# A change to a kernel

A Trainium2 kernel in raw Bass. Each change is traced through the code before it is run; then its result is given, and at the end why.

## The inputs

From the reference program:

~~~python
kernel_name = 'mk_flamingo_gated_d4_seqx_r8_b2ec23'
~~~

The reference program's inputs, by name, type and shape:

~~~text
x: float32 [16, 56, 256]
ctx_512: float32 [16, 1500, 64]
g_xattn: float32 [4]
g_ffn: float32 [4]
L0_xattn_Wq: float32 [256, 256]
L0_xattn_Wkv_expand: float32 [512, 64]
L0_xattn_Wout: float32 [256, 256]
L0_ffn_gate_w: float32 [64, 256]
L0_ffn_e_bias: float32 [64]
L0_ffn_w1: float32 [64, 128, 256]
L0_ffn_w2: float32 [64, 256, 128]
L0_ffn_shared_up_w: float32 [512, 256]
L0_ffn_shared_down_w: float32 [256, 512]
L1_xattn_Wq: float32 [2048, 256]
L1_xattn_w_kc_q: float32 [16, 128, 192]
L1_xattn_w_kc_kv: float32 [16, 128, 64]
L1_xattn_W_qr: float32 [16, 192, 64]
L1_xattn_W_kr: float32 [16, 64, 64]
L1_xattn_Wo: float32 [256, 2048]
L1_ffn_w_gate: float32 [1024, 256]
L1_ffn_w_up: float32 [1024, 256]
L1_ffn_w_down: float32 [256, 1024]
L1_ffn_ln_weight: float32 [1024]
L2_xattn_Wq: float32 [2048, 256]
L2_xattn_w_kc_q: float32 [16, 128, 192]
L2_xattn_w_kc_kv: float32 [16, 128, 64]
L2_xattn_W_qr: float32 [16, 192, 64]
L2_xattn_W_kr: float32 [16, 64, 64]
L2_xattn_Wo: float32 [256, 2048]
L2_ffn_gate_w: float32 [16, 256]
L2_ffn_w_gate: float32 [16, 176, 256]
L2_ffn_w_up: float32 [16, 176, 256]
L2_ffn_w_down: float32 [16, 256, 176]
L3_xattn_Wq: float32 [2048, 256]
L3_xattn_w_kc_q: float32 [16, 128, 192]
L3_xattn_w_kc_kv: float32 [16, 128, 64]
L3_xattn_W_qr: float32 [16, 192, 64]
L3_xattn_W_kr: float32 [16, 64, 64]
L3_xattn_Wo: float32 [256, 2048]
L3_ffn_rms_weight: float32 [256]
L3_ffn_router_w: float32 [256, 8]
L3_ffn_w_gate: float32 [8, 256, 128]
L3_ffn_w_up: float32 [8, 256, 128]
L3_ffn_w_down: float32 [8, 128, 256]
L3_ffn_sw_gate: float32 [256, 128]
L3_ffn_sw_up: float32 [256, 128]
L3_ffn_sw_down: float32 [128, 256]
~~~

## The kernel

This version passes the check below. Parts that the changes do not touch are left out, as marked.

~~~python
from itertools import count
import numpy as np
import concourse.bass as bass
from concourse import mybir
F32, F32R, BF16 = mybir.dt.float32, mybir.dt.float32r, mybir.dt.bfloat16
ALU = mybir.AluOpType
ACT = mybir.ActivationFunctionType
AX = mybir.AxisListType
P = 128
B, S, D = 16, 56, 256
T = B * S
NT = T // P
KD = D // P
HT = T // 2
L, DC = 1500, 64
NL, LP = 12, 125
H = 16
K1 = 128
DQ, DQH = 192, 96
# ... lines 20 to 24 left out
NS0, NG = NB0 - E0, E0 // 8
# ... lines 26 to 33 left out
    def __init__(self, nc, name, events, after=None):
        self.sem = after.sem if after else nc.alloc_semaphore(name)
# ... lines 36 to 38 left out
    def at(self, *event):
        return self.sem, self.value[event]
class Own:
    def __init__(self, nc, name):
        self.sem, self.value = nc.alloc_semaphore(name), 0
# ... lines 44 to 56 left out
    def sem(self, *load):
        return self.sems[self.slot[load]]
    def at(self, *load):
        return self.sems[self.slot[load]], self.value[load]
class Memory:
    def __init__(self, nc):
        self.nc, self.at, self.end, self.n = nc, (nc.sbuf_base + 31) // 32 * 32, nc.sbuf_usable_end, 0
# ... lines 64 to 70 left out
def rope_tables(length, dim):
# ... lines 72 to 74 left out
    return np.repeat(np.sin(angle), 2, axis=-1).astype(f), np.repeat(np.cos(angle), 2, axis=-1).astype(f)
def constants():
# ... lines 77 to 80 left out
    sin, cos = rope_tables(L, DC)
    signed = sin.copy()
    signed[:, :DC // 2] *= -1
    c["cos_k"] = cos.reshape(LP, NL * DC)
    c["sin_k"] = signed.reshape(LP, NL * DC)
    sin, cos = rope_tables(S, DQ)
    halves = [cos[:, :DQH], sin[:, :DQH], cos[:, DQH:], sin[:, DQH:]]
# ... lines 88 to 92 left out
    c["blockdiag"] = bd
    bd = np.zeros((64, NT, P), f)
    for n in range(2 * NT):
        bd[[n, 32 + n], n // 2] = 1
    c["blockdiag2"] = bd
    slot = np.tile((np.arange(CAP0) - CAP0 // 2).astype(f), (P, 1))
    c["slots"] = np.concatenate([slot, slot.T[np.arange(P) % CAP0, 0:1]], 1).astype(f)
    return c
def fold_order(layer, nbuf):
    pairs = H // 2
    steps = [[("fload", layer, p) for p in range(max(nbuf - 1, 1))]]
    for p in range(pairs):
        ahead = [("fload", layer, p + nbuf - 1)] if nbuf > 1 and p + nbuf - 1 < pairs else []
        behind = [("fload", layer, p + 1)] if nbuf == 1 and p + 1 < pairs else []
        steps.append(ahead + [("fu", layer, p)])
        if layer == 2:
            steps.append([("fm", layer, p)] + behind)
        else:
            steps += [[("fm", layer, p)], [("fg", layer, p)], [("fa", layer, p)] + behind]
    return steps
def context_order():
    steps = [[("cload", b) for b in range(4)], [("crot", 0)], [("cadd", 0), ("cload", 4)], [("crot", 1)], [("cadd", 1)]]
    for b in range(B):
        first = [("cstore", b - 1)] if b > 0 else []
        first += [("cload", b + 5)] if b + 5 < B else []
        first += [("crot", b + 2)] if b + 2 < B else []
        last = [("cadd", b + 2)] if b + 2 < B else []
        steps += [first + [("cturn", b, 0)], [], last, [("cturn", b, 1)], []]
    return steps + [[("cstore", B - 1)]]
def expert_order(blocks, side):
    slots = [(n, c) for n in range(blocks) for c in range(2)]
    order, free = [("fetch", n) for n in range(4)] + [("split", 0), ("split", 1), ("route", 0)], FFN_FREE[2 if blocks == NB2 else 3]
    side = list(side)
    for k in range(len(slots) + 4):
        if k < len(slots):
            n, c = slots[k]
            if c == 0 and 4 <= n + 3 < blocks:
                order.append(("fetch", n + 3))
            order.append(("up", n, c))
        if k in (0, 2):
            order.append(("route", 1 + k // 2))
            if k == 2:
                order += [("gload", n) for n in range(free, free + 3)]
        for x in {2: (), 3: (0,), 4: (1, 2)}.get(k, (k - 2,)):
            if 0 <= x < len(slots):
                n, c = slots[x]
                order.append(("gate", n, c))
                order += [("gload", n + 3)] if c == 1 and free <= n < blocks - 3 else []
        if k >= 4:
            order.append(("down", *slots[k - 4]))
            if slots[k - 4] == (blocks - 1, 0):
                order += [t for step in side for t in step]
                side = []
                order.append(("back", 0))
        if k < len(slots):
            n, c = slots[k]
            if side and k >= 2:
                order += side.pop(0)
            if c == 1 and n + 2 < blocks:
                order.append(("split", n + 2))
    return order + [("back", 1)] + ([("make", mt, 0) for mt in range(4, H // 2)] if blocks == NB2 else [])
def folding_ahead():
    pairs, steps = H // 2, []
    more = lambda part, p: [(part, 1, p + FOLD_BUFS[1])] if p + FOLD_BUFS[1] < pairs else []
    for p in range(pairs + 2):
        steps += [[("fu", 1, p)] + more("fload_r", p), [("fm", 1, p)] + more("fload_m", p)] if p < pairs else []
        steps += [[("fg", 1, p - 1)]] if 0 <= p - 1 < pairs else []
        steps += [[("fa", 1, p - 2)] + more("fload_a", p - 2)] if p >= 2 else []
    return steps
def sparse_order(side, last):
    order = [("fetch", n) for n in range(NS0)] + [("logits", 0), ("logits", 1), ("split", 0), ("split", 1)]
    slots, side, last = [(n, c) for n in range(NS0) for c in range(2)], list(side), list(last)
    for k in range(len(slots) + 3):
        if k < len(slots):
# ... lines 167 to 173 stand in the diff
            order.append(("gate", *slots[k - 1]))
        if k >= 3:
# ... lines 176 to 184 stand in the diff
        pick = lambda q: [("pick", q)] + ([("pload", q + 3)] if q + 3 < E0 // 2 else [])
        steps = [([("gsl", 0)] if g == 0 else []) + [("ups", g)], pick(q) if g > 0 else [],
                 [("comb", q - 1)] if g > 0 else [], ([("disp", g + 1, 0)] if more else []) + st(0) + ([("gturn", 0)] if g == 0 else []),
                 [("downs", q), ("downs", q + 1)], ([] if g > 0 else pick(0)) + pick(q + 1) + st(1), [("comb", q)],
                 ([("disp", g + 1, 1)] if more else []) + st(2), [("downs", q + 2), ("downs", q + 3)],
                 pick(q + 2), [("comb", q + 1)] + st(3),
                 [("gsl", g + 1)] if more else [], pick(q + 3), [("comb", q + 2)] + ([("gturn", g + 1)] if more else [])]
        for n, step in enumerate(steps):
            order += step
            if n == 6:
                order += [("wload", e) for e in range(8 * g + 12, min(8 * g + 16, E0))]
            if n == 13:
                order += [("wload", e) for e in range(8 * g + 16, min(8 * g + 20, E0))]
            if (g, n) in ((NG - 2, 0), (NG - 1, 0)):
                order += [(part, 1, g - 4) for part in FOLD_LOADS]
            if side:
                order += side.pop(0)
                if not side:
                    order += [(part, 1, p) for p in range(2) for part in FOLD_LOADS]
            elif g == NG - 1:
                order += last.pop(0)
    assert not side
    order += [("comb", E0 // 2 - 1), ("ot", 0), ("ot", 1)]
    for folds, tasks in TAIL:
        for _ in range(folds):
            order += last.pop(0)
        order += tasks
    assert not last
    return order
def core_order(merged):
    units = [(j, c) for j in range(NT) for c in range(3)]
    makes = [("make", 0, mt, 1) for mt in range(H // 2)] if merged else []
    order = [("queries", 0, n) for n in range(6)]
    order += makes[:2]
    for j in range(NT):
        order.append(("max_tile", 0, j))
        order += makes[{0: 2, 1: 3, 2: 4, 3: 5, 4: 6, 6: 7}[j]:][:1] if makes and j != 5 else []
    order += [("queries", 1, n) for n in range(4)]
    order += [("max_total", 0), ("max_spread", 0)]
    for b in range(B):
        todo = list(units) if b + 1 < B else []
        if b + 2 < B:
            order.append(("load_keys", b + 2))
        if b + 1 < B:
            order.append(("load_keys2", b + 1))
        for phase in range(2):
            for n in range(7):
                if n > 0:
                    order.append(("scores", b, 6 * phase + n - 1))
                if (phase, n) == (0, 3) and b + 1 < B:
                    order += [("queries", b + 1, 4), ("queries", b + 1, 5)]
                for _ in range(1 + (n + phase + 1) % 2 if todo else 0):
                    order.append(("max", b + 1, *todo.pop(0)))
            if phase == 0:
                order.append(("add", b, 3))
            elif b + 1 < B:
                order.append(("max_total", b + 1))
            if phase == 1 and b + 2 < B:
                order += [("queries", b + 2, n) for n in (2, 3)]
            for n in range(6):
                k = 6 * phase + n - 1
                if k >= 0:
                    order.append(("values", b, k))
                elif b > 0:
                    order.append(("values", b - 1, NL - 1))
                if (phase, n) == (0, 1) and b > 0:
                    order.append(("total", b - 1))
                if (phase, n) == (0, 5) and b + 2 < B:
                    order += [("queries", b + 2, n) for n in (0, 1)]
                if (phase, n) == (1, 2):
                    order += [("div", b - 1)] if b > 0 else []
                    order.append(("add", b, 9))
                    order += [("total", b)] if b == B - 1 else []
                if (phase, n) == (1, 3) and b + 1 < B:
# ... lines 259 to 262 left out
    order = [("scores", 0), ("scores", 1), ("soft", 0), ("soft", 1), ("scores", 2), ("sum", 0)]
# ... lines 264 to 271 left out
def bit_order(fold):
    order, fold = [("qin", 0), ("in", 0), ("qin", 1), ("in", 1), ("qin", 2)], list(fold)
    for k in range(NT + 5):
# ... lines 275 to 278 left out
        for _ in range(2):
            if fold:
                order += fold.pop(0)
# ... lines 282 to 307 left out
def upper_uses(order, f):
    out = []
    for t in order:
# ... lines 311 to 314 left out
        elif t[0] == "route" and f == 0 and t[1] == 5:
            out.append(("pos",))
        elif t[0] in ("disp", "gsl", "gturn", "ups", "downs"):
# ... lines 318 to 320 left out
        elif t[0] == "route" and t[1] == (7 if f == 0 else 2):
            out += [("turn_gates", a) for a in range(2)]
        elif t[0] in ("fu", "fm", "fg", "fa", "cturn", "in", "ynorm"):
# ... lines 324 to 336 left out
def build(nc, io, out, steps=8):
# ... lines 338 to 358 left out
    Y = mem.take("Y", [P, NT, D], F32)
# ... lines 360 to 371 left out
    def at(where):
        mem.at = where
# ... lines 374 to 479 left out
    ffn = {f: {} for f in (0, 2, 3)}
    m = ffn[0]
    at(norm_at)
    m["YtL"] = mem.take("YtL", [P, NT, D], F32R)
    at(folded_at)
    m["YtH"] = mem.take("YtH", [P, NT, D], F32R)
# ... lines 486 to 522 left out
    for name, d in (("WS", F32), ("WH", F32R), ("WL", F32R)):
        m[name] = [mem.take(name, [P, 512], d) for _ in range(NS0)]
# ... lines 525 to 530 left out
    m["EW"] = [mem.take("EW", [P, 512], F32) for _ in range(3 * NS0)]
# ... lines 532 to 535 left out
    cos, sin = mem.take("cos_k", [P, NL * DC], F32), mem.take("sin_k", [P, NL * DC], F32)
# ... lines 537 to 549 left out
    m["GT"] = mem.take("slots_turned", [E0, T], BF16)
    SS = nc.dram_tensor("slots_scratch", (E0, T), BF16, kind="Internal").ap()
# ... lines 552 to 557 left out
    for f in (2, 3):
        n_exp, top_n = {2: (E2, TOP2), 3: (E3, TOP3)}[f]
        m = ffn[f]
# ... lines 561 to 581 left out
        m["GT"] = mem.take("GT", [P, T], F32)
# ... lines 583 to 588 left out
    tiles = range(NT)
    rounds = [(r, i) for r in range(8) for i in tiles]
    turns = [(r, i) for r in (0, 1, 2, 4, 5, 6, 8) for i in tiles]
# ... lines 592 to 601 left out
    def flag(name, events, after=None):
# ... lines 603 to 605 left out
    met = count(1)
# ... lines 607 to 641 left out
    out_tiles = [(n, i) for n in range(4) for i in tiles]
# ... lines 643 to 654 left out
    gt_turned, gt_set = flag("gt_turned", gt_halves), flag("gt_set", gt_halves)
# ... lines 656 to 662 left out
    hh_set, hl_set, downed = (flag(n, per_ffn("gate")) for n in ("hh_set", "hl_set", "downed"))
# ... lines 664 to 667 left out
    tokens_high, tokens_low = flag("tokens_high", [(i,) for i in tiles]), flag("tokens_low", [(i,) for i in tiles])
    slot_of_set, w4_set = flag("slot_of_set", once), flag("w_pairs_set", once)
    st_set = flag("st_set", by_part)
    picked_in, xd_set = flag("picked_in", done(FFN[0], "disp")), flag("xd_set", done(FFN[0], "disp"))
# ... lines 672 to 698 left out
    sq_set, ms_set, rms_set, z_set = (flag("", [(i,) for i in tiles], x) for x in (ss_set, c_set, turned_set, xq_set))
# ... lines 700 to 711 left out
    wq_out = one("", 3, after=masks_in)
    eb_in, tri_in, rope_k_in = one("", after=v0_in), one("", after=wq_out), one("", 2, after=fold0_a)
    ss_out = one("", after=tri_in)
# ... lines 715 to 729 left out
    def upper_free(f, use):
        kind, key = use[0], use[1:]
# ... lines 732 to 734 left out
        if kind == "turn_gates" or kind == "back":
            return {"turn_gates": gt_set, "back": x_back}[kind].at(f, *key)
        if kind == "ynorm":
            return yl_set.at({0: 2, 1: 4, 2: 6}[f], *key)
        if kind in ("disp", "gsl", "gturn", "ups", "downs"):
            return {"disp": xd_set, "gsl": gg_set, "gturn": gs_set, "ups": h2_set, "downs": ydl_set}[kind].at(*key)
# ... lines 741 to 743 left out
    for f, order in ((0, FFN[0]), (1, FFN1), (2, FFN[2]), (3, FFN[3])):
# ... lines 745 to 768 left out
    def turned_keys(b, g, odd, row):
        return kt[b % 2][row:row + DC, 6 * g * LP:6 * (g + 1) * LP].rearrange("p (j k l) -> p j k l", k=2, l=LP)[:, :, odd, :]
# ... lines 771 to 778 left out
    def sp_fold_part(e, part, n, p):
        src = lambda name: io[f"a{n}_{name}"][:, 2 * p:2 * p + 2]
# ... lines 781 to 798 left out
    def sp_fold(e, n, p):
        src = lambda name: io[f"a{n}_{name}"][:, 2 * p:2 * p + 2]
# ... lines 801 to 811 left out
        if q >= 0:
            e.wait_ge(*fa_made.at(n, q))
        e.dma_start(buf["wq"][:, :, :], src("Wq")).then_inc(fold_a.sem(n, p), 16)
        e.dma_start(buf["wc"][:, :, :, :], src("WcT")).then_inc(fold_a.sem(n, p), 16)
    def sp_attention(e, n):
        if n == 2:
            sp_keys(e, n, 0)
        if n > 0:
            if n != 2:
                sp_keys2(e, n, 0)
                sp_keys(e, n, 1)
        if n == 2:
            e.dma_start(rope[:, :, :], io["rope_q"]).then_inc(rope_q_in.sem(), 16)
        if n == 2:
            stage_end(e, next(met))
        if n > 0:
            if n == 2:
                sp_keys2(e, n, 0)
            e.dma_start(bd[:, :], io["blockdiag"][0:NT]).then_inc(bd_in.sem(n), 16)
            if n == 2:
                sp_keys(e, n, 1)
            for t in CORES[n]:
                if t[0] == "load_keys":
                    sp_keys(e, n, t[1])
                elif t[0] == "load_keys2":
                    sp_keys2(e, n, t[1])
        stage_end(e, next(met))
        if n == 0:
            e.dma_start(ffn[0]["GW"][:, :, :], io["f0_gate"]).then_inc(gate_in.sem(0), 16)
            for k in range(NS0):
                e.dma_start(ffn[0]["WS"][k][:, :], io["f0_w"][k]).then_inc(ws_in.sem(0, k), 16)
            e.dma_start(ffn[0]["slots"][:, :], io["slots"]).then_inc(slots_in.sem(), 16)
            for k in range(3):
                e.dma_start(WQ[k], rounded[k][:, :]).then_inc(wq_out.sem(), 16)
        if n in (2, 3):
            e.dma_start(ffn[n]["GW"][:, :, :], io[f"f{n}_gate"]).then_inc(gate_in.sem(n), 16)
            if n == 3:
                e.dma_start(ffn[3]["rw"][:, :],
                            io["f3_rms"].rearrange("(a n) -> a n", a=1).broadcast_to([P, D])).then_inc(rms_in_w.sem(), 16)
            for k in range(4):
                e.dma_start(ffn[n]["WS"][k][:, :], io[f"f{n}_w"][k]).then_inc(ws_in.sem(n, k), 16)
        if n == 1:
            for k in range(3):
                e.dma_start(qs[k][:, :], WQ[k]).then_inc(wq_in.sem(k), 16)
        stage_end(e, next(met))
    def gate_rows(f, x):
        if f == 3:
            return (slice(0, P // 2), x), (slice(P // 2, P), x)
        first = x * P // I2
        cut = min((first + 1) * I2 - x * P, P)
        if cut == P:
            return (slice(0, P // 2), first), (slice(P // 2, P), first)
        return (slice(0, cut), first), (slice(cut, P), first + 1)
    def sp_experts(e, f):
        m = ffn[f]
        for kind, *t in FFN[f]:
            if kind == "fetch" and t[0] >= 4:
                n = t[0]
                e.wait_ge(*wh_set.at(f, n - 4))
                e.wait_ge(*wl_set.at(f, n - 4))
                e.dma_start(m["WS"][n % 4][:, :], io[f"f{f}_w"][n]).then_inc(ws_in.sem(f, n), 16)
            elif kind == "gload":
                n, = t
                x = n - FFN_FREE[f]
                if x == 0:
                    e.wait_ge(*gt_set.at(f, 1))
                    e.dma_start(GS[f - 2, 0:(E2 if f == 2 else E3), :], m["GT"][0:(E2 if f == 2 else E3), :]).then_inc(gs_out.sem(f), 16)
                    e.wait_ge(*gs_out.at(f))
                if x >= 3:
                    e.wait_ge(*gated.at(f, n - 3, 1))
                for rows, one_gate in gate_rows(f, x):
                    e.dma_start(m["GB"][x % 3][rows, :],
                                GS[f - 2, one_gate:one_gate + 1, :].broadcast_to([rows.stop - rows.start, T])).then_inc(gb_in.sem(f, n), 16)
# ... lines 885 to 892 stand in the diff
                for odd in range(2):
                    e.dma_start(m["PB"][q % 3][odd * CAP0:(odd + 1) * CAP0, :],
                                SS[2 * q + odd:2 * q + odd + 1, :].broadcast_to([CAP0, T])).then_inc(pb_in.sem(q), 16)
            elif kind == "wload":
                x, = t
                k = x % 4
                if x < 4:
                    e.wait_ge(*wh_set.at(f, k))
                    e.wait_ge(*wl_set.at(f, k))
                elif x < 12:
                    e.wait_ge(*downed.at(f, k, 1))
                else:
                    e.wait_ge(*sunk.at((x - 12) // 2))
                e.dma_start(m["EW"][x % 12][:, :], io["f0_w"][NS0 + x]).then_inc(ew_in.sem(x), 16)
# ... lines 907 to 919 stand in the diff
                            io["ctx"][b].rearrange("(p j) d -> p (j d)", j=NL)).then_inc(raw_in.sem(b), 16)
            elif kind == "cstore":
                b = t[0]
                e.wait_ge(*kl_set.at(b, 1))
                e.dma_start(KT[b], kt[b % 2][:, :].bitcast(F32)).then_inc(kt_out.sem(b), 16)
            elif kind == "fload":
                sp_fold(e, *t)
            elif kind in FOLD_LOADS:
                sp_fold_part(e, kind, *t)
        if f in (0, 2):
            e.wait_ge(*(fa_made.at(1, H // 2 - 1) if f == 0 else downed.at(2, NB2 - 1, 1)))
            sp_keys(e, f + 1, 0)
        stage_end(e, next(met))
    def sp_bits(e):
        e.dma_start(lw[:, :], io["f1_ln"].rearrange("(a n) -> a n", a=1).broadcast_to([P, I1])).then_inc(ln_in.sem(), 16)
        begun = False
        for kind, *t in FFN1:
            if kind == "fload":
                sp_fold(e, *t)
            elif not begun:
                begun = True
                for g in range(4):
                    hs = slice(4 * g, 4 * g + 4)
                    e.dma_start(Wq2[g // 2][:, 4 * (g % 2):4 * (g % 2) + 4, :], io["a2_Wq"][:, hs, :]).then_inc(heads_in.sem(g), 16)
                    e.dma_start(Wc2[:, hs, :], io["a2_Wc"][:, hs, :]).then_inc(heads_in.sem(g), 16)
        stage_end(e, next(met))
    def quarter(tile, r):
        return tile[32 * r:32 * r + 16, :, :].rearrange("k (a o) n -> k a o n", o=2)
    def heads_of(name, r):
        return io[name].rearrange("k (a r o) n -> k a r o n", r=4, o=2)[:, :, r]
    def sync_program(e):
        e.dma_start(ident[:, :], io["ident"]).then_inc(ident_in.sem(), 16)
        e.dma_start(X[:, :, :], io["x"].rearrange("b s d -> (b s) d").rearrange("(i p) d -> p i d", p=P)).then_inc(x_in.sem(), 16)
        e.dma_start(gates[:, 0:4], io["g_xattn"].rearrange("(a n) -> a n", a=1).broadcast_to([P, 4])).then_inc(g_in.sem(), 16)
        e.dma_start(gates[:, 4:8], io["g_ffn"].rearrange("(a n) -> a n", a=1).broadcast_to([P, 4])).then_inc(g_in.sem(), 16)
        for tile, name in ((Wq0, "a0_Wq"), (Wk0, "a0_Wk")):
            for r in range(4):
                e.dma_start(quarter(tile, r), heads_of(name, r)).then_inc(fold0_a.sem(), 16)
        e.dma_start(V0[:, :, :], io["ctx"][:, 0:S, :].rearrange("b l d -> l b d")).then_inc(v0_in.sem(), 16)
        e.dma_start(mtf[:, :], io["mask_t"]).then_inc(masks_in.sem(), 16)
        e.wait_ge(*fold0_m.at())
        e.wait_ge(*fold0_a.at())
        for k, name in enumerate(("f1_gate", "f1_up", "f1_down")):
            e.dma_start(raws[k][:, :], io[name]).then_inc(wraw_in.sem(k), 16)
        stage_end(e, next(met))
        for n in range(4):
            sp_attention(e, n)
            if n == 1:
                sp_bits(e)
            else:
                sp_experts(e, n)
        e.dma_start(out.rearrange("b s d -> (b s) d").rearrange("(i p) d -> p i d", p=P), X[:, :, :]).then_inc(x_stored.sem(), 16)
        e.wait_ge(*x_stored.at())
    def pe_turn(e, r, i, bank):
        e.wait_ge(*y_set.at(r, i) if r < 8 else z_set.at(i))
        for kd in range(KD):
            t = e.transpose(psum[:, bank, kd * P:(kd + 1) * P], Y[:, i, kd * P:(kd + 1) * P], ident[:, :])
        t.then_inc(y_turned.sem, 1)
    def pe_fold(e, f, kind, n, p):
        bank = upper(e, f, kind, n, p)
        buf = fold_bufs[n][p % FOLD_BUFS[n]]
        if kind == "fu":
            e.wait_ge(*fold_r.at(n, p))
            wr = buf["wr"]
            for odd in range(2):
                for c in range(2):
                    o = (odd * 2 + c) * DC
                    t = e.matmul(psum[0:DQH, bank, o:o + DC], wr[:, odd, c * DQH:(c + 1) * DQH], wr[:, odd, DQ:DQ + DC],
                                 start=True, stop=True)
            t.then_inc(fu_made.sem, 1)
        elif kind == "fm":
            e.wait_ge(*fold_m.at(n, p))
            for odd in range(2):
                t = e.matmul(psum[odd * DC:(odd + 1) * DC, bank, 0:D], buf["wv"][:, odd, :], buf["wo"][:, odd, :], start=True, stop=True)
# ... lines 994 to 1011 left out
        for kind, n in SETUP:
# ... lines 1013 to 1116 left out
        for kind, p in CORE0:
# ... lines 1118 to 1154 left out
    def pe_core(e, n):
# ... lines 1156 to 1158 left out
        for kind, b, *t in CORES[n]:
# ... lines 1160 to 1187 left out
            elif kind == "scores":
                k = t[0]
                m = g[n, b, k]
                pair, cols = 2 * (m % 2), slice(k * LP, (k + 1) * LP)
# ... lines 1192 to 1197 left out
                for c in range(2):
                    e.matmul(psum[0:LP, pair + c, 0:HT], K1t[b % 3][:, cols], Q1n[b % 3][:, half[c]], start=True, stop=False)
                for c in range(2):
                    i = e.matmul(psum[0:LP, pair + c, 0:HT], K2t[b % 2][:, cols], Q2n[b % 2][:, half[c]], start=False, stop=True)
                i.then_inc(scored.sem, 1)
            elif kind == "values":
# ... lines 1204 to 1207 left out
                for c in range(2):
                    i = e.matmul(psum[c * DC:(c + 1) * DC, 4 + b % 2, 0:HT], V[0:LP, b, k * DC:(k + 1) * DC],
                                 E[g[n, b, k] % NE][0:LP, half[c]], start=k == 0, stop=k == NL - 1)
                i.then_inc(valued.sem, 1)
            elif kind == "total":
# ... lines 1213 to 1223 left out
                for x in terms:
                    for c in range(2):
                        i = e.matmul(psum[c * DC:(c + 1) * DC, bank, 0:HT], ones[0:LP, 0:DC], x[0:LP, half[c]],
# ... lines 1227 to 1251 left out
    def pe_logits(e, f, i):
        m, n_exp = ffn[f], {2: E2, 3: E3}[f]
# ... lines 1254 to 1262 left out
    def pe_up(e, f, n, c):
        m, k = ffn[f], n % 4
# ... lines 1265 to 1273 left out
    def pe_experts(e, f):
        m, blocks, swiglu = ffn[f], FFN_BLOCKS[f], SWIGLU[f]
# ... lines 1276 to 1278 left out
        for kind, *t in FFN[f]:
# ... lines 1280 to 1282 left out
            elif kind == "down":
# ... lines 1284 to 1292 left out
                i.then_inc(downed.sem, 1)
# ... lines 1294 to 1299 left out
            elif kind == "route" and f == 0 and t[0] == 0:
                e.wait_ge(*lt_set.at(1))
                for i in tiles:
                    p = e.transpose(psum[:, 1, i * E0:(i + 1) * E0], m["LT"][:, tok(i)], ident[0:E0, 0:E0])
                p.then_inc(logits_made.sem, 1)
            elif kind == "disp":
                g, kd = t
                bank = upper(e, f, kind, g, kd)
                if (g, kd) == (0, 0):
                    e.wait_ge(*tokens_low.at(NT - 1))
                for i in tiles:
                    if kd == 0 and i % 2 == 0:
                        e.wait_ge(*st_set.at(g, i // 2))
                    for k, y in enumerate((m["YtH"], m["YtL"])):
# ... lines 1314 to 1316 left out
            elif kind == "gsl":
# ... lines 1318 to 1321 left out
                product(e, psum[0:16, bank, :], [(m["W4"][:, i, 4 * g:4 * g + 4, :].rearrange("p q k -> p (q k)"), m["ST"][g % 2][:, i, :])
                                                 for i in tiles]).then_inc(gate_summed.sem, 1)
# ... lines 1324 to 1359 left out
            elif kind == "route" and f == 0 and t[0] == 5:
                bank = upper(e, f, "pos")
                e.wait_ge(*mask_set.at())
                for i in tiles:
# ... lines 1364 to 1366 left out
            elif kind == "route" and t[0] == (7 if f == 0 else 2):
# ... lines 1368 to 1374 left out
            elif kind == "cturn":
# ... lines 1376 to 1378 left out
                for j in range(3):
                    p = e.transpose(psum[:, bank, j * LP:(j + 1) * LP], V[0:LP, b, (6 * g + 2 * j) * DC:(6 * g + 2 * j + 2) * DC],
                                    ident[0:LP, 0:LP])
# ... lines 1382 to 1390 left out
    def pe_back(e, f, c):
        for g, group in enumerate(BACK[c]):
            bank = upper(e, f, "back", c, g)
            e.wait_ge(*ot_set.at(f, c))
            for k, i in enumerate(group):
                for m in range(KD):
                    t = e.transpose(psum[:, bank, k * D + m * P:k * D + (m + 1) * P], ffn[f]["OT"][:, m, tok(i)], ident[:, :])
# ... lines 1398 to 1406 left out
    def pe_bits(e):
        for kind, *t in FFN1:
            if kind == "in":
# ... lines 1410 to 1412 left out
                for kd in range(KD):
                    p = e.transpose(psum[:, bank, kd * P:(kd + 1) * P], Y[:, i, kd * P:(kd + 1) * P], ident[:, :])
# ... lines 1415 to 1446 left out
        met = count(1)
# ... lines 1448 to 1500 left out
        for kind, n in SETUP:
# ... lines 1502 to 1549 left out
        for kind, p in CORE0:
# ... lines 1551 to 1570 left out
    def act_core(e, n):
# ... lines 1572 to 1574 left out
        for kind, b, *t in CORES[n]:
# ... lines 1576 to 1590 left out
            elif kind == "scores":
# ... lines 1592 to 1600 left out
                e.activation(E[m % NE][0:LP, :].rearrange("p (c q) -> p c q", c=2), psum[0:LP, pair:pair + 2, 0:HT],
# ... lines 1602 to 1614 left out
    def low_part(e, n, i):
        e.wait_ge(*ch_set.at(n, i))
        e.tensor_tensor(CL[i % 3][:, :, :], QR[:, :, tok(i)], CH[i % 3][:, :, :].bitcast(F32),
                        ALU.subtract).then_inc(low_flag(n, i).sem, 1)
# ... lines 1619 to 1645 left out
    def act_norm(e, r, i):
        e.wait_ge(*rstd_set.at(r, i))
        e.activation(Y[:, i, :], X[:, i, :], ACT.Identity, scale=rstd[:, i:i + 1], bias=shift[:, i:i + 1]).then_inc(y_set.sem, 1)
    def act_project_turn(e, n, i):
        act_turn(e, TURNED_NORM[n], i, 4 + i % 4)
        if n == 0:
            e.activation(ffn[0]["YtH"][:, i, :], Y[:, i, :], ACT.Copy).then_inc(tokens_high.sem, 1)
    def act_square(e, i):
        m = ffn[3]
# ... lines 1655 to 1657 left out
        e.activation(m["sq"][:, :], Y[:, i, :], ACT.Square, accum_out=m["ss"][:, i:i + 1]).then_inc(sq_set.sem, 1)
    def act_split(e, f, n):
        m = ffn[f]
        e.wait_ge(*ws_in.at(f, n))
        if n >= 4:
            e.wait_ge(*downed.at(f, n - 4, 1))
        e.activation(m["WH"][n % 4][:, :], m["WS"][n % 4][:, :], ACT.Copy).then_inc(wh_set.sem, 1)
    def act_up(e, f, n, c):
# ... lines 1666 to 1669 left out
        e.activation(ffn[f]["R"][x % 4][:, :], psum[:, upper_bank[f, ("up", n, c, 0)], 0:HT],
                     ACT.Silu if SWIGLU[f] else ACT.Relu).then_inc(r_set.sem, 1)
    def act_experts(e, f):
        m, free, swiglu = ffn[f], FFN_FREE[f], SWIGLU[f]
        for kind, *t in FFN[f]:
# ... lines 1675 to 1680 left out
            elif kind == "gate":
# ... lines 1682 to 1689 left out
                if x >= 4:
                    e.wait_ge(*downed.at(f, (x - 4) // 2, c))
                e.activation(m["HH"][x % 4][:, :], m["HF"][x % 4][:, :], ACT.Copy).then_inc(hh_set.sem, 1)
            elif kind == "route" and t[0] == 0:
# ... lines 1694 to 1704 left out
            elif kind == "disp":
# ... lines 1706 to 1730 left out
            elif kind == "cturn":
# ... lines 1732 to 1735 left out
                for odd in range(2):
                    i = e.activation(turned_keys(b, g, odd, 0), psum[odd * DC:(odd + 1) * DC, upper_bank[f, (kind, b, g)], 0:3 * LP]
                                     .rearrange("p (j l) -> p j l", l=LP), ACT.Copy)
# ... lines 1739 to 1741 left out
            elif kind == "ot" or (kind == "back" and f != 0):
                c, = t
                e.wait_ge(*(combined.at(E0 // 2 - 1, c) if f == 0 else downed.at(f, FFN_BLOCKS[f] - 1, c)))
# ... lines 1745 to 1765 left out
    def act_bits(e):
        for kind, *t in FFN1:
# ... lines 1768 to 1792 left out
            elif kind == "apply":
                i, = t
                e.wait_ge(*rstd_set.at(4, i))
                e.activation(Y[:, i, :], X[:, i, :], ACT.Identity, scale=rstd[:, i:i + 1], bias=shift[:, i:i + 1]).then_inc(y_set.sem, 1)
# ... lines 1797 to 1801 left out
        met = count(1)
# ... lines 1803 to 1822 left out
                act_experts(e, n)
            stage_end(e, next(met))
    def pool_rstd(e, r, i):
        e.wait_ge(*var_set.at(r, i))
        e.tensor_tensor(rstd[:, i:i + 1], rstd[:, i:i + 1], exponent[:, 0:1], ALU.pow).then_inc(rstd_set.sem, 1)
    def pool_scales(e, r, i):
        e.wait_ge(*var_set.at(r, i))
        e.tensor_tensor(rstd[:, i:i + 1], rstd[:, i:i + 1], exponent[:, 0:1], ALU.pow).then_inc(*pool_own.up())
        e.wait_ge(*pool_own.now())
        e.tensor_tensor(shift[:, i:i + 1], shift[:, i:i + 1], rstd[:, i:i + 1], ALU.mult).then_inc(rstd_set.sem, 1)
    def pool_core(e, n):
        g = {k: i for i, k in enumerate(per_core("scores"))}
        sums, lows = [], False
        e.memset(Q2n[0][0:DC, :].bitcast(F32), 0.0)
        for k in K2t:
            e.memset(k[0:DC, :].bitcast(F32), 0.0).then_inc(*pool_own.up())
        e.wait_ge(*pool_own.now())
        for k in K2t:
            e.memset(k[0:NT, :].bitcast(F32), 1.0).then_inc(*pool_own.up())
        e.wait_ge(*pool_own.now())
        e.nop().then_inc(rows_ready.sem, 1)
        for kind, b, *t in CORES[n]:
            if kind == "queries" and t[0] >= 4:
                odd = t[0] - 4
                if odd == 0:
                    e.wait_ge(*q1_set.at(n, b, 3))
                    if b >= 2:
                        e.wait_ge(*scored.at(n, b - 2, NL - 1))
                    if sums:
                        e.wait_ge(*sum_set.at(*sums[-1]))
                else:
                    e.wait_ge(*pool_own.now())
                raw, high, low = query_parts(Q1n[b % 3], Q2n[b % 2], b, odd, odd, DC)
                e.tensor_tensor(low, raw, high.bitcast(F32), ALU.subtract).then_inc(*(pool_own.up() if odd == 0 else (q2_set.sem, 1)))
                lows = (n, b, 5)
            elif kind == "scores" and by_pool(b, t[0]):
                k = t[0]
                if lows:
                    e.wait_ge(*q2_set.at(*lows))
                    lows = False
                a, x = SA[b % 2], E[g[n, b, k] % NE]
                if k == 1:
                    a, x = E[g[n, b, 0] % NE], E[g[n, b, 1] % NE]
                    if b >= 2:
                        e.wait_ge(*small_made.at(n, "total", b - 2))
                else:
                    e.wait_ge(*sum_set.at(n, b, ADDED[ADDED.index(k) - 1]))
                if k in PAIRED:
                    x = SB[list(PAIRED).index(k)]
                    e.wait_ge(*pair_set.at(n, b, k))
                else:
                    e.wait_ge(*exp_set.at(n, b, k))
                e.tensor_tensor(SA[b % 2][0:LP, :], a[0:LP, :], x[0:LP, :], ALU.add).then_inc(sum_set.sem, 1)
                sums.append((n, b, k))
    def pool_core0(e):
        for kind, p in CORE0:
            if kind == "sum":
                for odd in range(2):
                    e.wait_ge(*rden0_set.at(p, odd))
                    e.tensor_tensor(scores_of(p, odd), scores_of(p, odd), rden0[p % 3][:, odd, :].unsqueeze(2).broadcast_to([QT, 8, S]),
                                    ALU.mult).then_inc(norm0_set.sem, 1)
    def pool_project(e, n):
        if n == 0:
            low_part(e, n, 0)
        if low_by_pool(n, 1):
            low_part(e, n, 1)
        for i in tiles:
            if i + 2 < NT and low_by_pool(n, i + 2):
                low_part(e, n, i + 2)
            pool_scales(e, 1 + 2 * n, i)
            if n != 1 and i - SPLIT_AT[n] in (0, 1):
                pool_split(e, n, i - SPLIT_AT[n])
            if n == 3 and i >= 2:
# ... lines 1896 to 1904 stand in the diff
        e.tensor_tensor(rr3, rr3, exponent[:, 0:1], ALU.pow).then_inc(rms_set.sem, 1)
    def pool_split(e, f, n):
        m = ffn[f]
        e.wait_ge(*wh_set.at(f, n))
        e.tensor_tensor(m["WL"][n % 4][:, :], m["WS"][n % 4][:, :], m["WH"][n % 4][:, :].bitcast(F32),
# ... lines 1910 to 1915 stand in the diff
                    pool_split(e, f, t[0])
            elif kind == "gate":
                n, c = t
                u = (2 * n + c) % 4
                e.wait_ge(*hh_set.at(f, n, c))
                e.tensor_tensor(m["HL"][u][:, :], m["HF"][u][:, :], m["HH"][u][:, :].bitcast(F32), ALU.subtract).then_inc(hl_set.sem, 1)
            elif kind == "pick":
                q, = t
                e.wait_ge(*pb_in.at(q))
                if q == 0:
                    e.wait_ge(*slots_in.at())
                if q == 2:
                    e.wait_ge(*w4_set.at())
                if q >= 3:
                    e.wait_ge(*combined.at(q - 3, 1))
                e.tensor_scalar(m["S"][q % 3][:, :], m["PB"][q % 3][:, :], m["slots"][:, CAP0:CAP0 + 1], None,
                                ALU.is_equal).then_inc(s_set.sem, 1)
            elif kind == "crot":
                b, = t
                x, d = V[:, b, :].rearrange("p (j d) -> p j d", d=DC), DC // 2
                sin3 = sin[0:LP, :].rearrange("p (j d) -> p j d", d=DC)
                if b == 0:
                    e.wait_ge(*rope_k_in.at())
                e.wait_ge(*raw_in.at(b))
                if b > 0:
                    e.wait_ge(*v_set.at(b - 1))
                e.tensor_tensor(rot[0:LP, :, 0:d], x[0:LP, :, d:DC], sin3[:, :, 0:d], ALU.mult)
                e.tensor_tensor(rot[0:LP, :, d:DC], x[0:LP, :, 0:d], sin3[:, :, d:DC], ALU.mult).then_inc(rot_set.sem, 1)
            elif kind == "back" and f != 3:
                for group in BACK[t[0]]:
                    for i in group:
                        pool_scales(e, {0: 2, 2: 6}[f], i)
    def pool_bits(e):
        for kind, *t in FFN1:
            if kind == "square":
                i, = t
                if i == 0:
                    e.wait_ge(*ln_in.at())
                e.wait_ge(*ss_set.at(i))
                e.tensor_tensor(Hb[:, i, :], Hb[:, i, :], lw[:, :], ALU.mult).then_inc(hw_set.sem, 1)
            elif kind == "rms":
                i, = t
                e.wait_ge(*rms_in.at(i))
                e.tensor_tensor(rr[:, i:i + 1], rr[:, i:i + 1], exponent[:, 0:1], ALU.pow).then_inc(rms_out.sem, 1)
            elif kind == "down":
                pool_scales(e, 4, t[0])
    def gpsimd_program(e):
        met = count(1)
        e.wait_ge(*constant.at())
        for i in tiles:
            pool_rstd(e, 0, i)
        stage_end(e, next(met))
        for n in range(4):
            if n == 2:
                for u in range(2 * H):
                    e.wait_ge(*terms_set.at(u))
                    if u >= 4:
                        e.wait_ge(*uq_made.at((u - 4) // 2))
                    tm, tu = terms[u % 2], turned[u % 4]
                    e.tensor_tensor(tu[:, 0, :], tm[:, 0, :], tm[:, 1, :], ALU.subtract)
                    e.tensor_tensor(tu[:, 1, :], tm[:, 2, :], tm[:, 3, :], ALU.add).then_inc(turned_set.sem, 1)
            if n == 2:
                stage_end(e, next(met))
            if n == 0:
                pool_core0(e)
            else:
                pool_core(e, n)
                low_part(e, n, 0)
            stage_end(e, next(met))
            pool_project(e, n)
            stage_end(e, next(met))
            if n == 1:
                pool_bits(e)
            else:
# ... lines 1990 to 1999 left out
    def dve_apply(e, r, i):
        e.wait_ge(*rstd_set.at(r, i))
        e.tensor_scalar(Y[:, i, :], X[:, i, :], mv[:, i, 0:1], rstd[:, i:i + 1], ALU.subtract, ALU.mult).then_inc(y_set.sem, 1)
    def dve_turn(e, r, i, bank):
        e.wait_ge(*yh_set.at(r, i))
        e.tensor_tensor(YL[:, :, tok(i)], psum[:, bank, 0:KD * P].rearrange("p (k n) -> p k n", k=KD),
                        YH[:, :, tok(i)].bitcast(F32), ALU.subtract).then_inc(yl_set.sem, 1)
    def dve_fold_m(e, n, p, bank):
        e.wait_ge(*mh_set.at(n, p))
        e.tensor_tensor(ML[:, p, :], psum[:, bank, 0:D], MH[:, p, :].bitcast(F32), ALU.subtract).then_inc(ml_set.sem, 1)
    def dve_fold_a(e, n, p, bank, scale):
        e.wait_ge(*ah_set.at(n, p))
        e.scalar_tensor_tensor(AL[:, :, tok(p)], psum[:, bank, 0:KD * P].rearrange("p (k n) -> p k n", k=KD), scale,
                               AH[:, :, tok(p)].bitcast(F32), ALU.mult, ALU.subtract).then_inc(al_set.sem, 1)
    def dve_setup(e):
# ... lines 2015 to 2020 left out
        for i in tiles:
# ... lines 2022 to 2024 left out
        for kind, n in SETUP:
# ... lines 2026 to 2035 left out
    def dve_rope_queries(e):
        def head_weights(h):
            bh, bl = (x[h % 4][:, :, :].rearrange("p k q -> p (k q)") for x in (BH, BL))
            e.wait_ge(*bh_set.at(h))
            e.tensor_tensor(bl, psum[:, 0, 0:KD * DQ], bh.bitcast(F32), ALU.subtract).then_inc(bl_set.sem, 1)
# ... lines 2041 to 2075 left out
        for kind, p in CORE0:
# ... lines 2077 to 2097 left out
    def dve_core(e, n):
# ... lines 2099 to 2102 left out
        for kind, b, *t in CORES[n]:
# ... lines 2104 to 2130 left out
            elif kind == "add":
# ... lines 2132 to 2135 left out
                e0, e1 = (E[g[n, b, x] % NE][0:LP, :] for x in PAIRED[k])
                e.tensor_tensor(SB[list(PAIRED).index(k)][0:LP, :], e0, e1, ALU.add).then_inc(pair_set.sem, 1)
# ... lines 2138 to 2148 left out
    def dve_ternary(e, step):
# ... lines 2150 to 2159 left out
        e.scalar_tensor_tensor(q, raw, sw[:, step:step + 1], q, ALU.is_gt, ALU.subtract).then_inc(*dve_own.up())
    def dve_router(e, f):
        m = ffn[f]
# ... lines 2163 to 2165 left out
        e.tensor_tensor(m["GL"][:, :, :], m["GW"][:, :, :], m["GH"][:, :, :].bitcast(F32), ALU.subtract).then_inc(gate_w_set.sem, 1)
    def dve_project(e, n):
# ... lines 2168 to 2170 left out
        for i in range(NT + behind + 1 if behind else NT):
# ... lines 2172 to 2187 left out
            if n in (2, 3) and i == NT + 1:
                e.memset(ffn[n]["probs"][:, :, :], BIG).then_inc(*dve_own.up())
# ... lines 2190 to 2193 left out
    def dve_largest(e, i):
        e.wait_ge(*y_set.at(3, i))
        e.tensor_reduce(am[:, i:i + 1], Y[:, i, :], AX.X, ALU.max, apply_absolute_value=True).then_inc(*dve_own.up())
    def dve_rms(e, k):
        m = ffn[3]
# ... lines 2199 to 2205 left out
        if 0 <= i < NT:
            e.wait_ge(*rms_set.at(i))
            e.scalar_tensor_tensor(Y[:, i, :], Y[:, i, :], m["rr"][:, i:i + 1], m["rw"][:, :], ALU.mult, ALU.mult).then_inc(z_set.sem, 1)
# ... lines 2209 to 2211 left out
    def choose(e, values, n, tiles_of):
        v8, left, mask = tiles_of
        for i in tiles:
# ... lines 2215 to 2217 left out
        for i in tiles:
# ... lines 2219 to 2226 left out
    def dve_gates(e, f):
        m = ffn[f]
        n = {2: E2, 3: E3}[f]
        for a, w in enumerate((512, T - 512)):
            cols, bank = slice(a * 512, a * 512 + w), upper_bank[f, ("turn_gates", a)]
            e.wait_ge(*gt_turned.at(f, a))
            e.tensor_copy(m["GT"][0:n, cols], psum[0:n, bank, 0:w]).then_inc(gt_set.sem, 1)
    def dve_route0(e, step):
        m = ffn[0]
# ... lines 2236 to 2246 left out
        elif step == 1:
            e.wait_ge(*dve_own.now())
            for i in tiles:
# ... lines 2250 to 2257 left out
        elif step == 3:
# ... lines 2259 to 2261 left out
            e.tensor_scalar(m["low"][:, :, :], gm[:, :, :], 1.0, 1e30, ALU.subtract, ALU.mult).then_inc(*dve_own.up())
# ... lines 2263 to 2277 left out
        elif step == 7:
            for a, wide in enumerate((512, T - 512)):
                e.wait_ge(*gt_turned.at(0, a))
                e.tensor_copy(m["GT"][:, a * 512:a * 512 + wide], psum[0:E0, upper_bank[0, ("turn_gates", a)], 0:wide]).then_inc(gt_set.sem, 1)
        else:
# ... lines 2283 to 2297 left out
            e.tensor_tensor(m["W4"][:, :, :, 2:4], by_pair, m["W4"][:, :, :, 0:2].bitcast(F32), ALU.subtract).then_inc(w4_set.sem, 1)
    def dve_route(e, f, step):
        m = ffn[f]
        n, pr, ex = (E2 if f == 2 else E3), m["probs"], m["lexp"]
        if step == 0:
# ... lines 2303 to 2306 left out
            e.tensor_tensor(ex[:, :, :], lg, spread(m["lmax"], n), ALU.subtract).then_inc(logits_dve.sem, 1)
# ... lines 2308 to 2330 left out
    def dve_up(e, f, n, c):
        m, x = ffn[f], 2 * n + c
# ... lines 2333 to 2338 left out
    def dve_experts(e, f):
        m, free, swiglu = ffn[f], FFN_FREE[f], SWIGLU[f]
        for kind, *t in FFN[f]:
# ... lines 2342 to 2351 left out
            elif kind == "st":
# ... lines 2353 to 2376 left out
            elif kind == "downs":
# ... lines 2378 to 2380 left out
                e.scalar_tensor_tensor(m["YDL"][q % 3][:, :], psum[:, upper_bank[f, (kind, q)], 0:D], m["gs"][q // 4 % 2][:, q % 4:q % 4 + 1],
                                       m["YDH"][q % 3][:, :].bitcast(F32), ALU.mult, ALU.subtract).then_inc(ydl_set.sem, 1)
            elif kind == "route":
# ... lines 2384 to 2387 left out
            elif kind == "crot":
                b, = t
                if b == 0:
                    e.wait_ge(*rope_k_in.at())
                e.wait_ge(*rot_set.at(b))
                e.tensor_tensor(V[0:LP, b, :], V[0:LP, b, :], cos[0:LP, :], ALU.mult).then_inc(cos_set.sem, 1)
            elif kind == "cadd":
                b, = t
                x = V[0:LP, b, :].rearrange("p (j d) -> p j d", d=DC)
                e.wait_ge(*cos_set.at(b))
                e.tensor_tensor(x, x, rot[0:LP, :, :], ALU.add).then_inc(v_set.sem, 1)
            elif kind == "cturn":
                b, g = t
                e.wait_ge(*kh_set.at(b, g))
                for odd in range(2):
                    i = e.tensor_tensor(turned_keys(b, g, odd, DC), psum[odd * DC:(odd + 1) * DC, upper_bank[f, (kind, b, g)], 0:3 * LP]
                                        .rearrange("p (j l) -> p j l", l=LP), turned_keys(b, g, odd, 0).bitcast(F32), ALU.subtract)
# ... lines 2405 to 2434 left out
    def dve_bits(e):
# ... lines 2436 to 2444 left out
        for kind, *t in FFN1:
            if kind == "qin":
                i, = t
                quantise(e, Y[:, i, :], sx[:, i:i + 1], xq_set)
# ... lines 2449 to 2486 left out
        met = count(1)
# ... lines 2488 to 2558 left out
def program(nc, arrays, steps=8):
    io = {k: nc.dram_tensor("in_" + k, v.shape, F32, kind="ExternalInput").ap() for k, v in arrays.items()}
    out = nc.dram_tensor("out", (B, S, D), F32, kind="ExternalOutput").ap()
    build(nc, io, out, steps)
# ... lines 2563 to 2570 left out
~~~

## The check

Each version is built for the chip and then run in the instruction-level simulator with its race detector on. The run must end, and the outputs must be finite and agree with the reference within bounds. A version can fail by a data race, a semaphore race, a deadlock, NaN or inf, wrong values, a read of memory that it has not written, or a refusal by the build. The simulator fills memory that was never written with NaN and refuses most reads of bytes that still belong to an earlier tile.

## Change 1, to the kernel above

~~~diff
--- before.py
+++ after.py
@@ -167,7 +167,7 @@
             n, c = slots[k]
             order.append(("up", n, c))
             if k == 0:
-                order += [("route", r) for r in range(5)] + [("wload", e) for e in range(4)]
+                order += [("route", r) for r in range(5)] + side.pop(0) + [("wload", e) for e in range(4)]
             if c == 1 and n + 2 < NS0:
                 order.append(("split", n + 2))
         if 0 <= k - 1 < len(slots):
@@ -176,9 +176,9 @@
             order.append(("down", *slots[k - 3]))
         if k == len(slots):
             order.append(("route", 5))
-    order += [("wload", e) for e in range(4, 12)] + side.pop(0)
-    order += [("route", 6)] + [("st", 0, a) for a in range(4)] + [("route", 7), ("disp", 0, 0), ("route", 8), ("disp", 0, 1)]
-    order += [("st", 1, a) for a in range(4)] + [("pload", q) for q in range(3)]
+    order += [("wload", e) for e in range(4, 8)]
+    order += [("route", 6)] + [("st", 0, a) for a in range(4)] + [("route", 7), ("disp", 0, 0), ("swrite",), ("tables",), ("route", 8), ("disp", 0, 1)]
+    order += [("st", 1, a) for a in range(4)] + [("pload", q) for q in range(3)] + [("wload", e) for e in range(8, 12)]
     for g in range(NG):
         q, more = 4 * g, g + 1 < NG
         st = lambda a: [("st", g + 2, a)] if g + 2 < NG else []
@@ -885,8 +885,6 @@
             elif kind == "pload":
                 q, = t
                 if q == 0:
-                    e.wait_ge(*gt_set.at(0, 1))
-                    e.dma_start(SS[:, :], m["GT"][:, :]).then_inc(ss_out.sem(), 16)
                     e.wait_ge(*ss_out.at())
                 if q >= 3:
                     e.wait_ge(*s_set.at(q - 3))
@@ -907,13 +905,17 @@
             elif kind == "route" and f == 0 and t[0] == 0:
                 e.dma_start(m["eb"][:, :], io["f0_bias"].rearrange("(a n) -> a n", a=1).broadcast_to([P, E0])).then_inc(eb_in.sem(), 16)
                 e.dma_start(m["tri"][:, :], io["before"]).then_inc(tri_in.sem(), 16)
+            elif kind == "swrite":
+                e.wait_ge(*gt_set.at(0, 1))
+                e.dma_start(SS[:, :], m["GT"][:, :]).then_inc(ss_out.sem(), 16)
+            elif kind == "tables":
+                e.wait_ge(*downed.at(f, NS0 - 1, 1))
+                e.dma_start(cos[0:LP, :], io["cos_k"]).then_inc(rope_k_in.sem(), 16)
+                e.dma_start(sin[0:LP, :], io["sin_k"]).then_inc(rope_k_in.sem(), 16)
             elif kind == "cload":
                 b = t[0]
                 if b == 0:
                     e.wait_ge(*wq_out.at())
-                    e.wait_ge(*downed.at(f, NS0 - 1, 1))
-                    e.dma_start(cos[0:LP, :], io["cos_k"]).then_inc(rope_k_in.sem(), 16)
-                    e.dma_start(sin[0:LP, :], io["sin_k"]).then_inc(rope_k_in.sem(), 16)
                 if b >= 4:
                     e.wait_ge(*v_set.at(b - 4))
                 e.dma_start(V[0:LP, b, :],
@@ -1896,9 +1898,6 @@
                 pool_rms(e, i - 2)
         for i in (NT - 2, NT - 1) if n == 3 else ():
             pool_rms(e, i)
-        for i in tiles if n == 0 else ():
-            e.wait_ge(*tokens_high.at(i))
-            e.tensor_tensor(ffn[0]["YtL"][:, i, :], Y[:, i, :], ffn[0]["YtH"][:, i, :].bitcast(F32), ALU.subtract).then_inc(tokens_low.sem, 1)
     def pool_rms(e, i):
         rr3 = ffn[3]["rr"][:, i:i + 1]
         e.wait_ge(*ms_set.at(i))
@@ -1910,6 +1909,9 @@
                         ALU.subtract).then_inc(wl_set.sem, 1)
     def pool_experts(e, f):
         m = ffn[f]
+        for i in tiles if f == 0 else ():
+            e.wait_ge(*tokens_high.at(i))
+            e.tensor_tensor(m["YtL"][:, i, :], Y[:, i, :], m["YtH"][:, i, :].bitcast(F32), ALU.subtract).then_inc(tokens_low.sem, 1)
         for kind, *t in FFN[f]:
             if kind == "split":
                 if t[0] >= 2:
~~~

### Trace

1. The diff, hunk by hunk.
- Hunk 1: the first `side.pop(0)` moves from after the shared slots to k == 0, after routes 0 to 4.
- Hunk 2: new tasks `swrite` and `tables` follow `("disp", 0, 0)`; `wload` 8 to 11 move behind `pload` 0 to 2. Touches `EW`, `ew_in`, sync queue order.
- Hunk 3: `pload` 0 loses `gt_set.at(0, 1)` and the store `GT` to `SS`; `ss_out` wait stays.
- Hunk 4: `swrite` takes that store; `tables` takes the `cos`/`sin` loads and the `downed.at(f, NS0 - 1, 1)` wait out of `cload` 0.
- Hunk 5: the `YtL` subtraction leaves `pool_project`.
- Hunk 6: it opens `pool_experts` for f == 0. Touches `Y`, `YtH`, `YtL`, `tokens_high`, `tokens_low`.

2. What the first side step is. `context_order()` starts with `[("cload", b) for b in range(4)]`, and the tables lived in `cload` 0; the caller is left out, but the diff treats that pop as the four cloads. The count of pops is unchanged, so `assert not side` is met as before: one pop before the g loop in both versions.

3. Sync queue, old order: route 0 (`eb`, `tri`), wload 0 to 3, wload 4 to 11, cload 0 to 3, pload 0 to 2. New order: route 0, cload 0 to 3, wload 0 to 3, wload 4 to 7, swrite, tables, pload 0 to 2, wload 8 to 11.

4. Waits that stood ahead of cload 0 to 3 and no longer do: `wh_set.at(f, k)` and `wl_set.at(f, k)` (wload 0 to 3), `downed.at(f, k, 1)` (wload 4 to 11), `downed.at(f, NS0 - 1, 1)`. What remains is the preceding `stage_end` and `e.wait_ge(*wq_out.at())`. `if b >= 4` does not fire for b = 0 to 3.

5. Who else owns the bytes of `V[0:LP, 0:4, :]`? One batch is NL*DC = 768 fp32 = 3072 bytes a partition; four are 12288 bytes. `at(where)` lays tiles over one another, and the placement of `V` is left out. The kept wait tells something: `wq_out` counts 3 stores of `rounded[k]`, issued before the `stage_end`, so `V` plausibly overlays `rounded`, and that wait still guards it.

6. Did the `downed` wait guard `V` or the tables? In the old code it stood directly before the `cos` and `sin` loads, after `wq_out`. `cos`, `sin` are taken after `WS`, `WH`, `WL`, `EW` in the layer-0 block, with lines left out between; 3072 bytes each. The wait moves with them: `tables` runs `e.wait_ge(*downed.at(f, NS0 - 1, 1))` first. The printed lines give that pairing and show no overlap of `V` 0 to 3 with the shared-expert tiles. The question stays open on the allocation lines.

7. The tables now land later: after swrite, hence after `gt_set.at(0, 1)`. Readers: Pool `crot` 0 and DVE `crot` 0 both run `if b == 0: e.wait_ge(*rope_k_in.at())`. `crot` 0 is the second side step, popped at g = 0, n = 0, after `tables` in the order. Later b follow on the same engines behind that wait. Closed.

8. Shared semaphores. `eb_in, tri_in, rope_k_in = one("", after=v0_in), one("", after=wq_out), one("", 2, after=fold0_a)` and `ss_out = one("", after=tri_in)`. So `wq_out`, `tri_in`, `ss_out` share one counter; relative to `masks_in` base s: `wq_out` s+48, `tri_in` s+64, `ss_out` s+80.

9. Can the `wq_out` wait be met by a foreign increment? Route 0 issues the `tri` load with no wait on `wq_out`, and `cload` 0 then waits for s+48 with four DMAs issued on that counter. The Trainium skill, DMA: Bandwidth & Descriptors, warns that with two DMAs in flight on one semaphore the later one's completions can fill the count. So the question is whether the three `WQ` stores are known complete before `tri` is issued.

10. Test. The `WQ` stores are the last lines before `stage_end(e, next(met))` in `sp_attention`; `tri` is issued first in `sp_experts`. `stage_end` is left out. In the old order the wait for s+48 came after `downed.at(f, k, 1)` waits. Those order `tri` completion only if PE was by then behind a wait on `tri_in`, its own or another engine's: `("route", 5)` is appended at k == len(slots), while `down` of slots[k-3] runs up to k = len(slots)+2.

11. With `n % 4` buffers, twelve `EW` = `3 * NS0` and `x % 12`, NS0 = 4; len(slots) = 8. Route 5 sits at k = 8, after down slot 5. Down slots 6 and 7, that is (3,0) and (3,1), follow at k = 9, 10. Wload 7 waits `downed.at(0, 3, 1)`, so in the old order `cload` 0's `wq_out` wait came after PE's route 5, the "pos" matmul that uses `tri`. The wait on `tri_in` itself is in left-out lines, but `tri` must be landed there, meaning the counter had reached s+64 and all four DMAs were complete. The wait for s+48 was then unambiguous.

12. New order: the wait for s+48 directly follows the issue of `eb` and `tri` on the sync queue, with nothing between. The counter rises from s to s+64 through four DMAs. If the `WQ` stores are still unordered at that point, s+48 can be reached by two stores plus `tri`, or by partial counts of all four. The existence of the `wq_out` wait in `cload` 0, after a `stage_end`, indicates that `stage_end` is not relied on to complete those stores. The consequence: the wait is one that different increments can meet. One thing tells against this: `tri`'s increment was already unordered against the stores in the old code, and only the wait's position is new; the consumer's wait for s+64 needs all four and is sound.

13. `swrite`: waits `gt_set.at(0, 1)`, second DVE copy of route 7, which follows route 5, so `tri_in` at s+64 is past; `ss_out` at s+80 has one source. `pload` 0 waits it before reading `SS`. `tables` sits between and uses another counter. No cycle: `downed.at(0, 3, 1)` and route 7 need no later sync work.

14. Wload 8 to 11 wait `downed.at(f, k, 1)`, already passed. They precede `ups` 0 in the order; `pload` 0 to 2 wait only `ss_out`, so PE's use of experts 4 to 7... is unblocked once swrite lands. `ew_in` increments keep order 0 to 11. No deadlock.

15. `YtL` move. It now runs after `stage_end`, reading `Y` and `YtH` behind `tokens_high.at(i)`. PE `disp` (0,0) waits `tokens_low.at(NT - 1)`. Later writers of `Y` belong to `apply`, after `disp`. The operands are SBUF, legal on Pool. Pool's `split` 2, 3 queue behind seven subtractions that need nothing from this stage. `YtL` at `norm_at` is written later than before, behind a barrier, which adds order against what came before it.

16. Weighing. The moved tables, `swrite`, the wloads and `YtL` close on printed waits. The overlap of `V` 0 to 3 with live tiles is possible but not shown. The wait `wq_out.at()` moved from a point where the shared counter was known at s+64 to a point directly behind the issue of `tri` on the same counter; it is the first changed instruction of the stage to execute and is met on every schedule. The forecast is a semaphore race there, with a data race on `V` second and a pass possible if `stage_end` completes the stores.

Verdict before the run: it fails with a semaphore race (chance of passing: 33 in 100).

### Result

The version failed with a semaphore race.

~~~text
SemaphoreRace: SP (I-443) waits for semaphore $225 dma_mask_t0 >= 64, which can be met by SP (I-435) (incremented it to 32), SP (I-436) (incremented it to 48), SP (I-437) (incremented it to 64) and also by SP (I-436) (incremented it to 48), SP (I-437) (incremented it to 64), SP (I-441) (incremented it to 80): on hardware the wait may pass after either.
~~~

## Trying a fix

Step 12 found this fault. The wait for 64 is `cload` 0's `wq_out` wait (I-443). I-435 to I-437 are the three `WQ` stores, reaching 32, 48 and 64; I-441 is the `tri` load, reaching 80. The stores can be awaited before that load is issued, with the wait in route 0.

~~~diff
--- before.py
+++ after.py
@@ -905,4 +905,5 @@
             elif kind == "route" and f == 0 and t[0] == 0:
                 e.dma_start(m["eb"][:, :], io["f0_bias"].rearrange("(a n) -> a n", a=1).broadcast_to([P, E0])).then_inc(eb_in.sem(), 16)
+                e.wait_ge(*wq_out.at())
                 e.dma_start(m["tri"][:, :], io["before"]).then_inc(tri_in.sem(), 16)
             elif kind == "swrite":
@@ -915,6 +916,4 @@
             elif kind == "cload":
                 b = t[0]
-                if b == 0:
-                    e.wait_ge(*wq_out.at())
                 if b >= 4:
                     e.wait_ge(*v_set.at(b - 4))
~~~

With the wait ahead of `tri`, only the three stores can carry the counter to 64, and `tri` is ordered after them. `cload` 0 follows on the same queue, so `V` is still written after the stores. The wait needs only stores already issued, so no cycle arises. The remaining risk is the open overlap of `V` 0 to 3 with shared-expert tiles, which the lost `downed` wait may have guarded; the semaphore race could have hidden it. Chance of passing: 80 in 100.

The patched version passed the check.

The pass confirms that, with the wait ahead of `tri`, the checker finds no race, deadlock or wrong value; the patched version was not run on a chip. It cures the fault and gives up only the overlap of the `tri` load with unfinished `WQ` stores. The early `V` loads stay. Tying the message's numbers to lines rests in part on the left-out `one`, but the patch moves only this wait and the message is gone, which bears the tie out. The hunks were not tested one by one.

## Why change 1 failed

The deciding rule is that of the Trainium skill, DMA: Bandwidth & Descriptors: with several DMAs in flight on one semaphore, a later one's increments can fill the count. Before the change the wait stood behind those on `downed.at(f, k, 1)`, at k = 3 likely after `tri` was awaited. Hunk 1 put it directly behind the issue of `tri`, with the stores not yet known complete. There, on a chip, it could pass with one store unfinished.

The trace in hindsight. Step 12 decided it, built on the counter map of step 8. Three steps slip against the printed code. Step 14 ties experts 4 to 7 to `swrite`, yet `wload` 4 to 7 are issued before it, and of the first twelve only `wload` 8 to 11 stand behind it. Step 10 calls `tri` the first issue in `sp_experts`, yet the `eb` load precedes it. Step 16 calls the wait the first changed instruction of the stage to execute; that holds for the sync queue only, since the moved `YtL` subtractions open `pool_experts` on Pool and nothing printed orders them behind it. The result settles step 10's doubt: `stage_end` does not order the `WQ` stores before `tri` for the checker. The patched version keeps `cload` 0 to 3 early, so the overlap feared in steps 5 and 6 did not show in the simulator. Resting on left-out lines or a guess, among others: step 2 (the caller), step 5 (`V` over `rounded`), step 11 (NS0 = 4 and the `tri_in` wait) and step 15 (later writers of `Y`).

To carry over. When a DMA wait is moved earlier on a queue, or a DMA on its semaphore is moved ahead of it, list every DMA that shares the semaphore through `after=`. Check that none with a higher value is issued before the wait, unless the DMAs that the wait counts are known complete before that DMA is issued, or at the latest when the wait is reached.
